# A change to a kernel

A Trainium2 kernel in Tile. Each change is traced through the code before it is run; then its result is given, and at the end why.

## The inputs

The reference program's inputs, by name, type and shape:

~~~text
x: float32 [6250, 256]
src: int32 [100000]
dst: int32 [100000]
edge_weight: float32 [100000]
L0_gnn_W: float32 [256, 256]
L0_gnn_b: float32 [256]
L0_mix_Wq: float32 [256, 256]
L0_mix_Wkv: float32 [512, 256]
L0_mix_Wproj: float32 [256, 256]
L0_mix_bproj: float32 [256]
L0_ffn_router_w: float32 [32, 256]
L0_ffn_router_b: float32 [32]
L0_ffn_W1: float32 [32, 256, 64]
L0_ffn_b1: float32 [32, 64]
L0_ffn_W2: float32 [32, 64, 256]
L0_ffn_b2: float32 [32, 256]
L1_gnn_W: float32 [256, 256]
L1_gnn_a_l: float32 [1, 4, 64]
L1_gnn_a_r: float32 [1, 4, 64]
L1_mix_kln_weight: float32 [8, 1, 32]
L1_mix_kln_bias: float32 [8, 1, 32]
L1_mix_vln_weight: float32 [8, 1, 32]
L1_mix_vln_bias: float32 [8, 1, 32]
L1_ffn_gate_w: float32 [256, 16]
L1_ffn_gate_b: float32 [16]
L1_ffn_w1: float32 [16, 256, 512]
L1_ffn_b1: float32 [16, 512]
L1_ffn_w2: float32 [16, 512, 256]
L1_ffn_b2: float32 [16, 256]
L1_ffn_gamma: float32 [256]
L1_ffn_beta: float32 [256]
~~~

## The kernel

This version passes the check below. Parts that the changes do not touch are left out, as marked.

~~~python
from contextlib import ExitStack
import concourse.bass as bass
import concourse.tile as tile
from concourse import mybir
from concourse.bass import ds
from concourse._compat import with_exitstack
F32 = mybir.dt.float32
I32 = mybir.dt.int32
U32 = mybir.dt.uint32
AF = mybir.ActivationFunctionType
OP = mybir.AluOpType
AX = mybir.AxisListType
PSUM = bass.MemoryType.PSUM
DVE = mybir.EngineType.DVE
PE = mybir.EngineType.PE
SP = mybir.EngineType.SP
P = 128
N = 6250
C = 256
E = 100000
NT = 49
LAST = N - (NT - 1) * P
CH = 7
EC = 782
GS = 256
NG = (E + NT * (GS - 1)) // GS
ES = NG * GS // P
NW = (E + GS - 1) // GS
# ... lines 29 to 34 stand in the diff
    return LAST if t == NT - 1 else P
@with_exitstack
def gps_kernel(ctx, tc, x, src, dst, edge_weight, g0_W, g0_b, m0_WqT, m0_WkvT, m0_WpT, m0_bp,
               f0_rwT, f0_rb, f0_W1, f0_b1, f0_W2, f0_b2, g1_W, g1_al, g1_ar,
               m1_kw, m1_kb, m1_vw, m1_vb, f1_gw, f1_gb, f1_w1, f1_b1, f1_w2, f1_b2,
               f1_gamma, f1_beta, out):
    nc = tc.nc
    cst = ctx.enter_context(tc.tile_pool(name="cst", bufs=1))
    iota = cst.tile([P, P], F32, name="iota")
    nc.gpsimd.iota(iota, pattern=[[1, P]], base=0, channel_multiplier=0,
                   allow_small_or_imprecise_dtypes=True)
    pcol = cst.tile([P, 1], F32, name="pcol")
    nc.gpsimd.iota(pcol, pattern=[[1, 1]], base=0, channel_multiplier=1,
                   allow_small_or_imprecise_dtypes=True)
    ident = cst.tile([P, P], F32, name="ident")
    nc.vector.tensor_scalar(ident, iota, pcol, None, op0=OP.is_equal)
    before = cst.tile([P, P], F32, name="before")
    nc.vector.tensor_scalar(before, iota, pcol, None, op0=OP.is_gt)
    ones = cst.tile([P, P], F32, name="ones")
    nc.vector.memset(ones, 1.0)
    eps = cst.tile([P, 1], F32, name="eps")
    nc.vector.memset(eps, LN_EPS)
    xs = cst.tile([P, NT, C], F32, name="xs")
    nc.vector.memset(xs[:, NT - 1, :], 0.0)
    def load_x():
# ... lines 60 to 62 left out
        nc.sync.dma_start(xs[:LAST, NT - 1, :], x[(NT - 1) * P:N, :])
    zero = cst.tile([P, 4 * C], F32, name="zero")
    nc.vector.memset(zero, 0.0)
    def weight(pool, w, name):
        t = pool.tile([P, w.shape[0] // P, w.shape[1]], F32, name=name)
        nc.sync.dma_start(t, w.rearrange("(c p) o -> p c o", p=P))
        return t
    def row(pool, b, name):
        n = b.shape[-1]
        t = pool.tile([1, n], F32, name=name)
        nc.sync.dma_start(t, bass.AP(tensor=b.tensor, offset=b.offset, ap=[[n, 1], [1, n]]))
        return t
    def spread(pool, b, name):
        t = pool.tile([P, C], F32, name=name)
        nc.sync.dma_start(t, bass.AP(tensor=b.tensor, offset=b.offset, ap=[[0, P], [1, C]]))
        return t
    def layernorm(pool, src_t, out_t, n):
        st = pool.tile([P, CH, 6], F32, name="ln_st")
# ... lines 81 to 83 left out
        for i in range(n):
            nc.vector.bn_stats(st[:, i, :], src_t[:, i, :])
            nc.vector.bn_aggr(mv[:, i, :], st[:, i, :])
        nc.scalar.activation(sd[:, :n], mv[:, :n, 1], AF.Sqrt, bias=eps)
        nc.vector.reciprocal(rs[:, :n], sd[:, :n])
        for i in range(n):
            nc.vector.tensor_scalar(out_t[:, i, :], src_t[:, i, :], mv[:, i, 0:1], rs[:, i:i + 1],
                                    op0=OP.subtract, op1=OP.mult)
    def transposed(pool, pps, t, name):
        p = pps.tile([P, 2, P], F32, name="tr")
        for c in range(2):
            nc.tensor.transpose(p[:, c, :], t[:, c * P:(c + 1) * P], ident)
        s = pool.tile([P, 2, P], F32, name=name)
        nc.scalar.copy(s, p)
        return s
    def affine(p, aT, w, brow):
        for c in range(2):
            nc.tensor.matmul(p, aT[:, c, :], w[:, c, :], start=c == 0, stop=False)
        nc.tensor.matmul(p, ones[0:1, :], brow, start=False, stop=True)
    def slots(pool, tmp, pps, bk, ncol, nb, gs, pad):
        cnt = pool.tile([P, nb], F32, name="s_cnt")
        for b in range(nb):
            eq = tmp.tile([P, ncol], F32, name="s_eq")
            nc.vector.tensor_scalar(eq, bk, float(b), None, op0=OP.is_equal, op1=OP.add,
# ... lines 108 to 110 left out
        nc.tensor.matmul(pp[:, 1, :], ones, cnt, start=True, stop=True)
        gi = pool.tile([P, 2, nb], I32, name="s_gi")
        nc.vector.tensor_scalar(gi[:, 0, :], pp[:, 1, :], float(gs - 1), None, op0=OP.add)
# ... lines 114 to 118 left out
        nc.vector.tensor_tensor_scan(gend, gn, gn, 0.0, op0=OP.add, op1=OP.bypass)
# ... lines 120 to 122 left out
        nc.vector.scalar_tensor_tensor(base[:, :nb], gbeg, float(gs), pp[:, 0, :],
                                       op0=OP.mult, op1=OP.add)
        nc.vector.tensor_scalar(base[:, :nb], base[:, :nb], -1.0, None, op0=OP.add)
        nc.vector.memset(base[:, nb:], float((pad or 0) - 1))
        pos = pool.tile([P, ncol], F32, name="s_pos")
        nc.vector.memset(pos, 0.0)
        for b in range(nb if pad is None else nb + 1):
            eq = tmp.tile([P, ncol], F32, name="s_eq")
            nc.vector.tensor_scalar(eq, bk, float(b), None, op0=OP.is_equal)
            sc = tmp.tile([P, ncol], F32, name="s_sc")
            nc.vector.tensor_tensor_scan(sc, eq, eq, 0.0, op0=OP.add, op1=OP.bypass)
            nc.vector.scalar_tensor_tensor(sc, sc, base[:, b:b + 1], eq, op0=OP.add, op1=OP.mult)
            nc.vector.tensor_add(pos, pos, sc)
        return pos, gbeg, gend
    def owners(pool, gend, nb, ng):
        gi = pool.tile([1, ng], F32, name="o_gi")
        nc.gpsimd.iota(gi, pattern=[[1, ng]], base=0, channel_multiplier=0,
                       allow_small_or_imprecise_dtypes=True)
        own = pool.tile([1, ng], F32, name="o_own")
        nc.vector.memset(own, 0.0)
        for b in range(nb - 1):
            nc.vector.scalar_tensor_tensor(own, gi, gend[0:1, b:b + 1], own,
                                           op0=OP.is_ge, op1=OP.add)
        return own
    def edge_sort(pool, tmp, pps):
# ... lines 148 to 154 left out
        ki = edges(dst, I32, NT * P)
        nc.vector.tensor_scalar(rec[:, :, 1], ki, float(NT * P - 1), None, op0=OP.min)
        hi = tmp.tile([P, EC], I32, name="e_int")
# ... lines 158 to 160 left out
        nc.vector.tensor_copy(rec[:, :, 0], edges(src, I32, 0))
        nc.vector.tensor_copy(rec[:, :, 2], edges(edge_weight, F32, 0.0))
        pos, _, _ = slots(pool, tmp, pps, bk, EC, NT, 1, E)
        tr = pool.tile([P, EC], I32, name="u_row")
        nc.vector.tensor_copy(tr, pos)
        table = tc.dram_tile([P * EC, 3], F32, name="u_table")
        for c in range(EC):
            st = nc.gpsimd.indirect_dma_start(
                out=table, out_offset=bass.IndirectOffsetOnAxis(ap=tr[:, c:c + 1], axis=0),
                in_=rec[:, c, :], in_offset=None)
            tc.declare_no_dep(st.ins, group="u_table", reason="every edge has a row of its own")
            tc.add_to_no_dep_group("u_table", st.ins)
        back = pool.tile([P, EC, 3], F32, name="u_back")
        nc.sync.dma_start(back, table.rearrange("(p c) w -> p c w", c=EC))
        for k, t in enumerate(sw):
            o = tmp.tile([P, EC], I32 if k < 2 else F32, name=f"u_o{k}")
            nc.vector.tensor_copy(o, back[:, :, k])
            nc.sync.dma_start(t.rearrange("(p c) -> p c", c=EC), o)
    def windows(pool, pps, key, shift, low, own, by, words):
        key = key[:NW * GS].rearrange("(w s) -> w s", s=GS)
        nb = NW // P
        rest = NW - nb * P
        kb = pool.tile([P, 3, nb + 1], I32, name="kb")
# ... lines 184 to 186 left out
        for k, (w0, s) in enumerate(((0, 0), (0, GS - 1), (1, 0))):
            n = NW - w0
            with nc.allow_non_contiguous_dma(reason="a word of each window"):
                nc.sync.dma_start(kb[:, k, :nb], key[w0:w0 + nb * P, s:s + 1].rearrange(
                    "(b p) o -> p (b o)", p=P))
                nc.sync.dma_start(kb[:n - nb * P, k, nb:], key[w0 + nb * P:NW, s:s + 1])
        ti = pool.tile([P, 3, nb + 1], I32, name="ti")
        nc.vector.tensor_scalar(ti, kb, shift, None, op0=OP.arith_shift_right)
        tf = pool.tile([P, 3, nb + 1], F32, name="tf")
        nc.vector.tensor_scalar(tf, ti, float(low), None, op0=OP.subtract)
        cd = pool.tile([P, 2, nb + 1], F32, name="cd")
        nc.vector.tensor_sub(cd, tf[:, 1:3, :], tf[:, 0:2, :])
        nc.vector.tensor_scalar(cd[:, 0, :], cd[:, 0, :], 1.0, None, op0=OP.add)
        nc.vector.tensor_scalar(cd[:, 1, :], cd[:, 1, :], -1.0, None, op0=OP.add)
        pw = pps.tile([P, 2, nb + 1], F32, name="pw")
        nc.tensor.matmul(pw[:, 0, :], before, cd[:, 0, :], start=True, stop=True)
        nc.tensor.matmul(pw[:, 1, :], ones, cd[:, 0, :], start=True, stop=True)
        tot = pool.tile([P, 2, nb + 1], F32, name="tot")
        nc.vector.tensor_copy(tot[:, 0, :], pw[:, 1, :])
        nc.vector.tensor_tensor_scan(tot[:, 1, :], tot[:, 0, :], tot[:, 0, :], 0.0,
                                     op0=OP.add, op1=OP.bypass)
# ... lines 208 to 212 left out
        nc.gpsimd.iota(gi, pattern=[[1, GP]], base=0, channel_multiplier=0,
                       allow_small_or_imprecise_dtypes=True)
        gc = pool.tile([P, GP // P], F32, name="gc")
        nc.gpsimd.iota(gc, pattern=[[P, GP // P]], base=0, channel_multiplier=1,
# ... lines 217 to 226 left out
        wb = pps.tile([P, GP // P, 2], F32, name="wb")
        for g in range(GP // P):
            for b in range(nb + 1):
                nc.tensor.matmul(wb[:, g, :], cmp[:, b, g * P:(g + 1) * P], od[:, :, b],
                                 start=b == 0, stop=False)
            nc.tensor.matmul(wb[:, g, :], ones[0:1, :], first, start=False, stop=True)
        wi = pool.tile([P, GP // P], I32, name="wi")
        nc.vector.tensor_scalar(wi, wb[:, :, 0], float(NW - 1), None, op0=OP.min)
        nt = pool.tile([P, GP // P], F32, name="nt")
        nc.vector.tensor_add(nt, wb[:, :, 1], gc)
        nc.vector.tensor_scalar(nt, nt, float(P), None, op0=OP.mult)
# ... lines 238 to 241 left out
        nc.vector.scalar_tensor_tensor(orow, wr, tf[0:1, 0, 0:1], gi[0:1, :], op0=OP.add, op1=OP.add)
        nc.vector.tensor_scalar(orow[:, :NG], orow[:, :NG], float(NT - 1), None, op0=OP.min)
        for t, n in zip(own, by):
            nc.vector.tensor_scalar(t, orow[:, :NG], float(n), None, op0=OP.mult)
        for g in range(GP // P):
            ts = slice(2 * g * P, min(2 * (g + 1) * P, ES))
            n = (ts.stop - ts.start) // 2
            def put(val, out):
                tp = pps.tile([P, 2, P], F32, name="tp", bufs=2)
                for j in range(2):
# ... lines 252 to 264 stand in the diff
        return v
    def expert_slots(name, ne, nk):
        ns = (N * nk + ne * (P - 1)) // P
        xs_d = tc.dram_tile([ns * P, C], F32, name=name + "_xs")
        ys_d = tc.dram_tile([ns * P, C], F32, name=name + "_ys")
        for j in range(0, ns, 4):
            n = min(4, ns - j)
# ... lines 272 to 278 stand in the diff
        val = [pool.tile([P, GS], F32, name=f"val{k}") for k in range(2)]
        nc.vector.tensor_copy(val[0], raw[0])
        nc.vector.tensor_scalar(val[1], raw[1], nt, None, op0=OP.subtract)
# ... lines 282 to 299 stand in the diff
        for t, a, pad in ((si, src, NT * P - 1), (di, dst, 0)):
            nc.vector.memset(t[rows_ // 32 * 32:, :], pad)
            nc.scalar.dma_start(t[:rows_, :], a[0:rows_ * SC].rearrange("(p c) -> p c", c=SC))
            nc.scalar.dma_start(t[rows_:rows_ + 1, :E - rows_ * SC],
                                a[rows_ * SC:E].rearrange("(o c) -> o c", o=1))
        nc.vector.tensor_scalar(si, si, LB, TAG, op0=OP.logical_shift_left, op1=OP.bitwise_or)
        key = tmp.tile([P, SC], F32, name="o_x")
        nc.vector.tensor_tensor(key.bitcast(I32), si, di, op=OP.bitwise_or)
        pint = pool.tile([P, 1], I32, name="o_p")
        nc.vector.tensor_copy(pint, pcol)
        bit = pool.tile([P, 8], I32, name="o_bit")
        for i in range(8):
            nc.vector.tensor_scalar(bit[:, i:i + 1], pint, i, 1, op0=OP.arith_shift_right,
                                    op1=OP.bitwise_and)
        sg = pool.tile([P, 8], F32, name="o_sg")
        nc.vector.tensor_scalar(sg, bit, -2.0, 1.0, op0=OP.mult, op1=OP.add)
# ... lines 316 to 318 left out
        def signed(x, i):
            y = tmp.tile([P, SC], F32, name="o_x")
            nc.vector.tensor_scalar(y, x, ch[:, i:i + 1], None, op0=OP.mult)
# ... lines 322 to 325 left out
        def step(x, h, flip=False, psum=False):
            y = tmp.tile([P, SC], F32, name="o_x")
            (a, b), (c, d) = halves(x, h), halves(y, h)
            if psum:
                e = pool.tile([P, SC // 2], F32, name="o_z").rearrange("p (n h) -> p n h", h=h)
                nc.scalar.copy(e, b)
# ... lines 332 to 339 left out
        def turned(x):
            p = pps.tile([P, SC], F32, name="o_t")
            for b in range(SC // P):
                s = slice(b * P, (b + 1) * P)
                nc.tensor.transpose(p[:, s], x[:, s], ident)
# ... lines 345 to 348 left out
            for j in reversed(range(k)):
                x = step(x, 1 << j)
        for k in range(7):
            x = turned(signed(x, k + 1))
            for j in reversed(range(k + 1)):
                x = step(x, 1 << j, psum=j == k)
            x = turned(x)
            for j in reversed(range(10)):
# ... lines 357 to 364 stand in the diff
    full = (P - 1) * EC
    with tc.tile_pool(name="c0", bufs=1) as cp, tc.tile_pool(name="c0p", bufs=1, space=PSUM) as cps:
        da = cp.tile([P, EC], I32, name="da")
        db = cp.tile([P, EC], I32, name="db")
        nc.vector.memset(da[P - 32:, :], 0)
        nc.vector.memset(db[P - 32:, :], N)
        nc.sync.dma_start(da[:P - 1, :], dst[0:full].rearrange("(p c) -> p c", c=EC))
        nc.sync.dma_start(da[P - 1:P, :E - 1 - full], dst[full:E - 1].rearrange("(o c) -> o c", o=1))
        nc.scalar.dma_start(db[:P - 1, :], dst[1:full + 1].rearrange("(p c) -> p c", c=EC))
        nc.scalar.dma_start(db[P - 1:P, :E - 1 - full], dst[full + 1:E].rearrange("(o c) -> o c", o=1))
        padi = cp.tile([1, 2, P * EC - E], I32, name="padi")
# ... lines 376 to 386 left out
        nc.vector.scalar_tensor_tensor(down, da, 0.0, db, op0=OP.add, op1=OP.is_gt, accum_out=nd)
        np_ = cps.tile([P, 1], F32, name="np")
        nc.tensor.matmul(np_, ones, nd, start=True, stop=True)
        ndi = cst.tile([1, 1], I32, name="ndi")
        nc.vector.tensor_copy(ndi, np_[0:1, :])
# ... lines 392 to 394 left out
    with tc.If(falls[0] > 0):
        with tc.tile_pool(name="u0", bufs=1) as up, tc.tile_pool(name="u0t", bufs=2) as ut, \
                tc.tile_pool(name="u0p", bufs=1, space=PSUM) as ups:
            edge_sort(up, ut, ups)
    with tc.tile_pool(name="l0", bufs=1) as lp:
        lo0 = lp.tile([P, ES], F32, name="lo0")
        wt0 = lp.tile([P, ES], F32, name="wt0")
        idx0 = lp.tile([P, ES], I32, name="idx0")
        agg = lp.tile([P, NT * C], F32, name="agg")
        xnT = lp.tile([P, 2, NT * P], F32, name="xnT")
        wq = weight(lp, m0_WqT, "wq")
        wkv = weight(lp, m0_WkvT, "wkv")
        wp = weight(lp, m0_WpT, "wp")
        bp = row(lp, m0_bp, "bp")
        with tc.tile_pool(name="w0", bufs=1) as wpl, tc.tile_pool(name="x0w", bufs=2) as xw, \
                tc.tile_pool(name="w0p", bufs=1, space=PSUM) as wps, \
                tc.tile_pool(name="x0p", bufs=2, space=PSUM) as xps:
            w0 = weight(wpl, g0_W, "w0")
            b0 = spread(wpl, g0_b, "b0")
            windows(wpl, wps, sw[1], 7, 0, [own0], [C], words0)
            for t0 in range(0, NT, CH):
                xn = agg[:, t0 * C:(t0 + CH) * C].rearrange("p (t c) -> p t c", c=C)
                layernorm(xw, xs[:, t0:t0 + CH, :], xn, CH)
                for i in range(CH):
                    t = t0 + i
                    r = rows(t)
                    p = xps.tile([P, 2, P], F32, name="tr")
                    for c in range(2):
                        nc.tensor.transpose(p[:, c, :], xn[:, i, c * P:(c + 1) * P], ident)
                    xT = xnT[:, :, t * P:(t + 1) * P]
                    nc.scalar.copy(xT, p)
# ... lines 426 to 429 left out
                    nc.scalar.copy(y, pr)
                    nc.sync.dma_start(xw_d[t * P:t * P + r, :], y[:r, :])
                nc.vector.tensor_copy(xn, b0[:, None, :].to_broadcast([P, CH, C]))
        with tc.tile_pool(name="g0w", bufs=4) as gw, \
                tc.tile_pool(name="g0p", bufs=2, space=PSUM) as gps:
            def linear_attention():
                with tc.tile_pool(name="m0", bufs=1) as mp, tc.tile_pool(name="m0w", bufs=2) as mw:
# ... lines 437 to 441 left out
                    def elu1(o, p, shape):
                        lo = mw.tile(shape, F32, name="elu_lo")
                        nc.vector.tensor_scalar(lo, p, 0.0, None, op0=OP.min)
                        ex = mw.tile(shape, F32, name="elu_ex")
                        nc.scalar.activation(ex, lo, AF.Exp)
                        nc.vector.scalar_tensor_tensor(o, p, 0.0, ex, op0=OP.max, op1=OP.add)
                    with tc.tile_pool(name="m0p", bufs=2, space=PSUM) as pps, \
                            tc.tile_pool(name="m0c", bufs=1, space=PSUM) as pcs:
                        cps = [pcs.tile([P, P + 1], F32, name=f"ctx{i}") for i in range(2)]
                        for t in range(NT):
# ... lines 452 to 456 left out
                            k = mw.tile([P, C], F32, name="k")
                            elu1(k, kv[:, :C], [P, C])
                            v1 = v1s[t % 3]
                            nc.scalar.copy(v1[:, :, :P], kv[:, C:].rearrange("p (h d) -> p h d", h=2))
# ... lines 461 to 469 left out
                    with tc.tile_pool(name="m0q", bufs=1, space=PSUM) as pps:
# ... lines 471 to 496 left out
            for g in range(NG):
                if g % 8 == 0:
                    off = group_values(own0, g, DVE, (NT - 1) * C)
                ps = gps.tile([P, C], F32, name="ps")
                for j in range(2):
# ... lines 502 to 504 left out
                    S = gw.tile([P, P], F32, name="S")
                    nc.vector.tensor_scalar(S, iota, lo0[:, t:t + 1], wt0[:, t:t + 1],
                                            op0=OP.is_equal, op1=OP.mult)
                    nc.tensor.matmul(ps, S, xg, start=j == 0, stop=j == 1)
                a = agg[:, ds(off[g % 8], C)]
                nc.vector.tensor_tensor(a, a, ps, op=OP.add)
# ... lines 511 to 516 left out
        for t0 in range(0, NT, CH):
            a = agg[:, t0 * C:(t0 + CH) * C]
            x_ = xs[:, t0:t0 + CH, :].rearrange("p t c -> p (t c)")
            nc.vector.scalar_tensor_tensor(x_, a, 0.0, x_, op0=OP.max, op1=OP.add)
    def experts(name, ne, nk, hid, w1_d, b1_d, w2_d, b2_d, rw_d, rb_d, ns, xs_d, ys_d, finish, beside=None):
        nc_f = (hid + P - 1) // P
        hp_ = min(hid, P)
        with tc.tile_pool(name=name, bufs=1) as fp, tc.tile_pool(name=name + "w", bufs=2) as fw:
            rw = weight(fp, rw_d, "rw")
# ... lines 526 to 533 left out
            top = fp.tile([P, NT, 8], F32, name="top")
            nc.vector.memset(top[:, NT - 1, :], 0.0)
            with tc.tile_pool(name=name + "p", bufs=2, space=PSUM) as pps:
                for t0 in range(0, NT, CH):
                    layernorm(fw, xs[:, t0:t0 + CH, :], xn[:, t0:t0 + CH, :], CH)
                    for t in range(t0, t0 + CH):
                        r = rows(t)
                        xT = transposed(fw, pps, xn[:, t, :], "xT")
                        lp = pps.tile([P, ne], F32, name="lp")
                        affine(lp, xT, rw, rb)
                        lg = fw.tile([P, ne], F32, name="lg")
                        nc.scalar.copy(lg, lp)
                        nc.vector.max(top[:r, t, :], lg[:r, :])
                        ti = fw.tile([P, 8], U32, name="ti")
                        nc.vector.max_index(ti[:r, :], top[:r, t, :], lg[:r, :])
                        nc.vector.tensor_copy(key[:r, :, t], ti[:r, :nk])
                pos, gbeg, gend = slots(fp, fw, pps, key.rearrange("p k t -> p (k t)"), nk * NT,
                                        ne, P, None)
                pi = fp.tile([P, nk * NT], I32, name="pi")
                nc.vector.tensor_copy(pi, pos)
                own = owners(fp, gend, ne, ns)
                owni = fp.tile([1, ns], I32, name="owni")
                nc.vector.tensor_copy(owni, own)
                ge = fp.tile([P, 2], F32, name="ge")
                for k, gg in enumerate((gbeg, gend)):
                    p1 = pps.tile([P, 1], F32, name="lp")
                    nc.tensor.matmul(p1[:ne], gg[0:1, :], ones[0:1, 0:1], start=True, stop=True)
                    nc.vector.tensor_copy(ge[:ne, k:k + 1], p1[:ne])
                ti_ = fp.tile([ne, ns], F32, name="tidx")
                nc.gpsimd.iota(ti_, pattern=[[1, ns]], base=0, channel_multiplier=0,
# ... lines 564 to 567 left out
                nc.vector.scalar_tensor_tensor(hot, ti_, ge[:ne, 0:1], late,
                                               op0=OP.is_ge, op1=OP.subtract)
            for k in range(nk):
                for t in range(NT):
                    r = rows(t)
                    st = nc.gpsimd.indirect_dma_start(
                        out=xs_d, in_=xn[:r, t, :], in_offset=None,
                        out_offset=bass.IndirectOffsetOnAxis(
                            ap=pi[:r, k * NT + t:k * NT + t + 1], axis=0))
                    tc.declare_no_dep(st.ins, group=name, reason="every token has rows of its own")
                    tc.add_to_no_dep_group(name, st.ins)
            if beside:
                beside()
            with tc.tile_pool(name=name + "q", bufs=2, space=PSUM) as pps, \
                    tc.tile_pool(name=name + "v", bufs=3) as fv:
                for i in range(ns):
                    if i % 8 == 0:
                        ex = group_values(owni, i, SP, ne - 1)
                    e = ex[i % 8]
                    w1 = fv.tile([P, 2, hid], F32, name="w1")
                    nc.sync.dma_start(w1, w1_d[ds(e, 1), :, :].rearrange("o (c p) f -> p (o c) f", p=P))
                    w2 = fv.tile([hp_, nc_f, C], F32, name="w2")
                    nc.sync.dma_start(w2, w2_d[ds(e, 1), :, :].rearrange("o (c p) f -> p (o c) f", p=hp_))
# ... lines 591 to 594 left out
                    hot_b = hot[:, i:i + 1].to_broadcast([ne, P])
                    for f in range(nc_f):
                        fs = slice(f * P, f * P + hp_)
                        for c in range(2):
                            nc.tensor.matmul(hpz[:, f, :], w1[:, c, fs], xT[:, c, :],
# ... lines 600 to 608 left out
                    nc.scalar.activation(y, yp, AF.Relu if nk == 1 else AF.Copy)
                    nc.scalar.dma_start(ys_d[i * P:(i + 1) * P, :], y)
            finish(fp, fw, xn, top, pi, ys_d)
    def finish0(fp, fw, xn, top, pi, ys_d):
        for t in range(NT):
            yg = fw.tile([P, C], F32, name="yg", bufs=4)
            gather(yg, ys_d, pi[:, t:t + 1])
            nc.vector.tensor_add(xs[:, t, :], xs[:, t, :], yg)
    def order1():
        with tc.tile_pool(name="e1", bufs=1) as ep, tc.tile_pool(name="e1t", bufs=3) as et, \
                tc.tile_pool(name="e1p", bufs=1, space=PSUM) as eps_:
# ... lines 620 to 630 stand in the diff
            w1 = weight(mp, g1_W, "g1w")
            al = spread(mp, g1_al, "al")
            ar = spread(mp, g1_ar, "ar")
            kw, kb, vw, vb = (spread(mp, a, n) for a, n in
                              ((m1_kw, "kw"), (m1_kb, "kb"), (m1_vw, "vw"), (m1_vb, "vb")))
            xn = mp.tile([P, NT, C], F32, name="xn")
            kvp = [pcs.tile([P, P], F32, name=f"kv{i}") for i in range(2)]
            kv_sb = mp.tile([P, 2, P], F32, name="kv_sb")
            nc.vector.memset(kv_sb, 0.0)
            for t0 in range(0, NT, CH):
                layernorm(mw, xs[:, t0:t0 + CH, :], xn[:, t0:t0 + CH, :], CH)
                xc = xn[:, t0:t0 + CH, :]
                for t in range(t0, t0 + CH):
                    r = rows(t)
                    xT = transposed(mw, pps, xn[:, t, :], "xT")
# ... lines 646 to 660 stand in the diff
                nc.vector.tensor_scalar(mean, mean, 1.0 / 32, None, op0=OP.mult)
                cen = mp.tile([P, CH * 8, 32], F32, name="cen")
                nc.vector.tensor_tensor(cen, x4, mean[:, :, None].to_broadcast([P, CH * 8, 32]),
                                        op=OP.subtract)
                sq = mp.tile([P, CH * 8, 32], F32, name="sq")
                nc.scalar.activation(sq, cen, AF.Square)
                sd = mw.tile([P, CH * 8], F32, name="sd")
                nc.vector.tensor_reduce(sd, sq, AX.X, OP.add)
                nc.scalar.activation(sd, sd, AF.Sqrt, scale=1.0 / 31)
                nc.vector.tensor_scalar(sd, sd, LN_EPS, None, op0=OP.add)
                nc.vector.reciprocal(sd, sd)
                nc.vector.tensor_tensor(cen, cen, sd[:, :, None].to_broadcast([P, CH * 8, 32]),
                                        op=OP.mult)
# ... lines 674 to 676 left out
                for o, w, b in ((kk, kw, kb), (vv, vw, vb)):
                    nc.vector.tensor_tensor(o, nrm, w[:, None, :].to_broadcast([P, CH, C]), op=OP.mult)
                    nc.vector.tensor_tensor(o, o, b[:, None, :].to_broadcast([P, CH, C]), op=OP.add)
                for i in range(CH):
                    r = rows(t0 + i)
                    for hh in range(2):
                        s = slice(hh * P, (hh + 1) * P)
                        nc.tensor.matmul(kvp[hh], kk[:r, i, s], vv[:r, i, s],
                                         start=t0 + i == 0, stop=t0 + i == NT - 1)
            for hh in range(2):
                for j in range(4):
                    b = slice(32 * j, 32 * j + 32)
                    nc.vector.tensor_scalar(kv_sb[b, hh, b], kvp[hh][b, b], 1.0 / N, None, op0=OP.mult)
            for t in range(NT):
                xT = transposed(mw, pps, xn[:, t, :], "xT")
                op = pps.tile([P, 2, P], F32, name="hp")
                for hh in range(2):
                    nc.tensor.matmul(op[:, hh, :], xT[:, hh, :], kv_sb[:, hh, :], start=True, stop=True)
# ... lines 695 to 790 stand in the diff
            nc.vector.reciprocal(den, den)
            for t in range(NT):
                av = accv[:, t, :C].rearrange("p (k d) -> p k d", k=4)
                nc.vector.tensor_tensor(av, av, den[:, t, :, None].to_broadcast([P, 4, 64]), op=OP.mult)
                nc.vector.tensor_add(xs[:, t, :], xs[:, t, :], accv[:, t, :C])
    def finish1(fp, fw, xn, top, pi, ys_d):
        gam = spread(fp, f1_gamma, "gam")
        bet = spread(fp, f1_beta, "bet")
        wt = fp.tile([P, 2, NT], F32, name="wt")
        df = fp.tile([P, NT], F32, name="df")
        nc.vector.tensor_sub(df, top[:, :, 1], top[:, :, 0])
        nc.scalar.activation(df, df, AF.Exp)
        nc.vector.tensor_scalar(wt[:, 0, :], df, 1.0, None, op0=OP.add)
        nc.vector.reciprocal(wt[:, 0, :], wt[:, 0, :])
        nc.vector.tensor_mul(wt[:, 1, :], df, wt[:, 0, :])
        for t0 in range(0, NT, CH):
            for t in range(t0, t0 + CH):
                for k in range(2):
                    yg = fw.tile([P, C], F32, name="yg", bufs=6)
                    gather(yg, ys_d, pi[:, k * NT + t:k * NT + t + 1])
                    nc.vector.scalar_tensor_tensor(xn[:, t, :], yg, wt[:, k, t:t + 1], xn[:, t, :],
                                                   op0=OP.mult, op1=OP.add)
            xc = xn[:, t0:t0 + CH, :]
            yn = fw.tile([P, CH, C], F32, name="yn")
            layernorm(fw, xc, yn, CH)
            nc.vector.tensor_tensor(yn, yn, gam[:, None, :].to_broadcast([P, CH, C]), op=OP.mult)
            nc.vector.tensor_tensor(yn, yn, bet[:, None, :].to_broadcast([P, CH, C]), op=OP.add)
            nc.vector.tensor_tensor(yn, yn, xs[:, t0:t0 + CH, :], op=OP.add)
            for t in range(t0, t0 + CH):
                r = rows(t)
                nc.sync.dma_start(out[t * P:t * P + r, :], yn[:r, t - t0, :])
# ... lines 822 to 833 left out
def _program(inputs):
# ... lines 835 to 838 left out
    for name in _INS:
# ... lines 840 to 846 left out
        args.append(nc.dram_tensor(f"in_{name}", a.shape, mybir.dt.from_np(a.dtype),
                                   kind="ExternalInput").ap())
    args.append(nc.dram_tensor("out_0", (N, C), F32, kind="ExternalOutput").ap())
# ... lines 850 to 857 left out
~~~

## The check

Each version is built for the chip and then run in the instruction-level simulator with its race detector on. The run must end, and the outputs must be finite and agree with the reference within bounds. A version can fail by a data race, a semaphore race, a deadlock, NaN or inf, wrong values, a read of memory that it has not written, or a refusal by the build. The simulator fills memory that was never written with NaN and refuses most reads of bytes that still belong to an earlier tile. Tile gives a tile its slot at its first write; tiles of one tag take their slots in the order in which the code first writes them, while other ready work may be reordered; a deadlock over slots is found when the kernel is built.

## Change 1, to the kernel above

~~~diff
--- before.py
+++ after.py
@@ -29,6 +29,8 @@
 GP = 512
 SC = 1024
 LB = 13
+GT = 32
+LOW = -3.0e38
 TAG = 1 << 30
 LN_EPS = 1e-5
 def rows(t):
@@ -252,13 +254,13 @@
                     nc.tensor.transpose(tp[:, j, :], val[:, j * P:(j + 1) * P], ident)
                 nc.scalar.copy(out[:, ts].rearrange("p (g j) -> p g j", j=2),
                                tp[:, :, :n].rearrange("p j g -> p g j"))
-            words(pool, wi[:, g:g + 1], nt[:, g:g + 1], put)
+            words(pool, wi[:, g:g + 1], nt[:, g:g + 1], put, g, n)
     def gather(o, tab, idx):
         nc.gpsimd.indirect_dma_start(
             out=o, out_offset=None, in_=tab,
             in_offset=bass.IndirectOffsetOnAxis(ap=idx, axis=0))
-    def group_values(t, g, engine, top):
-        n = min(8, t.shape[1] - g)
+    def group_values(t, g, engine, top, n=8):
+        n = min(n, t.shape[1] - g)
         _, v = nc.values_load_multi_w_load_instructions(
             t[0:1, g:g + n], engines=[engine], min_val=0, max_val=top,
             skip_runtime_bounds_check_because="a count of comparisons, scaled")
@@ -272,7 +274,7 @@
             nc.sync.dma_start(xs_d[j * P:(j + n) * P, :].rearrange("(p t) c -> p (t c)", p=P),
                               zero[:, :n * C])
         return ns, xs_d, ys_d
-    def words0(pool, wi, nt, put):
+    def words0(pool, wi, nt, put, g, n):
         raw = [pool.tile([P, GS], F32 if k == 2 else I32, name=f"raw{k}", bufs=2) for k in range(3)]
         for r, t in zip(raw, sw):
             gather(r, t.rearrange("(w s) -> w s", s=GS), wi)
@@ -282,18 +284,36 @@
         put(val[0], idx0)
         put(val[1], lo0)
         put(raw[2], wt0)
-    def words1(pool, wi, nt, put):
-        raw = pool.tile([P, GS], I32, name="raw", bufs=2)
-        gather(raw, srt1[:NW * GS].rearrange("(w s) -> w s", s=GS), wi)
+    def words1(pool, wi, nt, put, g, n):
+        view = srt1[:NW * GS].rearrange("(w s) -> w s", s=GS)
+        raw = pool.tile([P, GS + 1], I32, name="raw", bufs=2)
+        gather(raw[:, 1:], view, wi)
+        wb = pool.tile([P, 1], I32, name="wb", bufs=2)
+        nc.vector.tensor_scalar(wb, wi, -1.0, 0.0, op0=OP.add, op1=OP.max)
+        prev = pool.tile([P, GS], I32, name="prev", bufs=2)
+        gather(prev, view, wb)
+        nc.vector.tensor_copy(raw[:, 0:1], prev[:, GS - 1:])
         it = pool.tile([P, GS], I32, name="it", bufs=2)
-        nc.vector.tensor_scalar(it, raw, (1 << LB) - 1, None, op0=OP.bitwise_and)
-        is_ = pool.tile([P, GS], I32, name="is", bufs=2)
+        nc.vector.tensor_scalar(it, raw[:, 1:], (1 << LB) - 1, None, op0=OP.bitwise_and)
+        is_ = pool.tile([P, GS + 1], I32, name="is", bufs=2)
         nc.vector.tensor_scalar(is_, raw, LB, None, op0=OP.arith_shift_right)
         val = [pool.tile([P, GS], F32, name=f"val{k}") for k in range(2)]
         nc.vector.tensor_copy(val[0], it)
-        nc.vector.tensor_scalar(val[1], is_, nt, float(TAG >> LB), op0=OP.subtract, op1=OP.subtract)
+        nc.vector.tensor_scalar(val[1], is_[:, 1:], nt, float(TAG >> LB), op0=OP.subtract,
+                                op1=OP.subtract)
         put(val[0], idx1)
         put(val[1], lo1)
+        pen = pool.tile([P, GS], F32, name="pen", bufs=2)
+        nc.vector.tensor_tensor(pen, is_[:, 1:], is_[:, :GS], op=OP.is_equal)
+        nc.vector.tensor_scalar(pen, pen, 1.0, -LOW, op0=OP.subtract, op1=OP.mult)
+        sp = pool.tile([P, 2, 2], F32, name="sp", bufs=2)
+        nc.vector.tensor_copy(sp[:, 0, :], pen[:, ::P])
+        nc.vector.tensor_reduce(sp[:, 1, :], pen.rearrange("p (j s) -> p j s", j=2)[:, :, 1:],
+                                AX.X, OP.min)
+        g0 = g * P
+        nc.sync.dma_start(pen_d[g0 * GS:(g0 + n) * GS].rearrange("(g s) -> g s", s=GS), pen[:n, :])
+        for k, d in enumerate((q_d, sp_d)):
+            nc.sync.dma_start(d[2 * g0:2 * (g0 + n)].rearrange("(g j) -> g j", j=2), sp[:n, k, :])
     def edge_order(pool, tmp, pps, out):
         si, di = (tmp.tile([P, SC], F32, name="o_x").bitcast(I32) for _ in range(2))
         rows_ = E // SC
@@ -357,8 +377,11 @@
                 x = step(x, 1 << j, psum=j == 9)
         nc.sync.dma_start(out.rearrange("(p c) -> p c", c=SC), x.bitcast(I32))
     own0 = cst.tile([1, NG], I32, name="own0")
-    own1 = [cst.tile([1, NG], I32, name=f"own1_{i}") for i in range(3)]
+    own1 = [cst.tile([1, NG], I32, name=f"own1_{i}") for i in range(2)]
     srt1 = tc.dram_tile([P * SC], I32, name="srt1")
+    pen_d = tc.dram_tile([(ES + 1) * P], F32, name="pen_d")
+    q_d = tc.dram_tile([ES + 1], F32, name="q_d")
+    sp_d = tc.dram_tile([ES], F32, name="sp_d")
     xw_d = tc.dram_tile([N, C], F32, name="xw_d")
     sw = [tc.dram_tile([P * EC], dt, name=n) for n, dt in
           (("s_src", I32), ("s_dst", I32), ("s_wgt", F32))]
@@ -620,11 +643,19 @@
             edge_order(ep, et, eps_, srt1)
     experts("f0", 32, 1, 64, f0_W1, f0_b1, f0_W2, f0_b2, f0_rwT, f0_rb,
             *slots_f0, finish0, order1)
-    h_d = tc.dram_tile([N, C], F32, name="h_d")
-    hr_d = tc.dram_tile([N, 4], F32, name="hr_d")
+    CR = C + 4
+    h_d = tc.dram_tile([N, CR], F32, name="h_d")
     with tc.tile_pool(name="g1", bufs=1) as gp, ExitStack() as ctx_edge:
-        hlm = gp.tile([P, NT, 8], F32, name="hlm")
-        hr = gp.tile([P, NT, 4], F32, name="hr")
+        hl = gp.tile([P, NT, 4], F32, name="hl")
+        lo1 = gp.tile([P, ES], F32, name="lo1")
+        idx1 = gp.tile([P, ES], I32, name="idx1")
+        with tc.tile_pool(name="w1", bufs=1) as wpl, \
+                tc.tile_pool(name="w1p", bufs=1, space=PSUM) as wps:
+            windows(wpl, wps, srt1, LB + 7, TAG >> (LB + 7), own1, [4, CR], words1)
+            last = wpl.tile([1, P], F32, name="last")
+            nc.vector.memset(last, LOW)
+            nc.sync.dma_start(pen_d[ES * P:].rearrange("(o s) -> o s", o=1), last)
+            nc.sync.dma_start(q_d[ES:].rearrange("(o s) -> o s", o=1), last[:, 0:1])
         with tc.tile_pool(name="m1", bufs=1) as mp, tc.tile_pool(name="m1w", bufs=2) as mw, \
                 tc.tile_pool(name="m1p", bufs=2, space=PSUM) as pps, \
                 tc.tile_pool(name="m1c", bufs=1, space=PSUM) as pcs:
@@ -646,15 +677,15 @@
                     hp = pps.tile([P, C], F32, name="hp")
                     for c in range(2):
                         nc.tensor.matmul(hp, xT[:, c, :], w1[:, c, :], start=c == 0, stop=c == 1)
-                    h = mw.tile([P, C], F32, name="h")
+                    hh_ = mw.tile([P, CR], F32, name="h")
+                    h = hh_[:, :C]
                     nc.vector.tensor_scalar(h, hp, 0.0, None, op0=OP.min)
                     nc.vector.scalar_tensor_tensor(h, hp, 0.0, h, op0=OP.max, op1=OP.add)
-                    nc.sync.dma_start(h_d[t * P:t * P + r, :], h[:r, :])
-                    for a, o in ((al, hlm[:, t, 0:4]), (ar, hr[:, t, :])):
+                    for a, o in ((al, hl[:, t, :]), (ar, hh_[:, C:])):
                         pr = mw.tile([P, 4, 64], F32, name="pr")
                         nc.vector.tensor_mul(pr.rearrange("p k d -> p (k d)"), h, a)
                         nc.vector.tensor_reduce(o, pr, AX.X, OP.add)
-                    nc.sync.dma_start(hr_d[t * P:t * P + r, :], hr[:r, t, :])
+                    nc.sync.dma_start(h_d[t * P:t * P + r, :], hh_[:r, :])
                 x4 = xc.rearrange("p t (h d) -> p (t h) d", d=32)
                 mean = mw.tile([P, CH * 8], F32, name="mean")
                 nc.vector.tensor_reduce(mean, x4, AX.X, OP.add)
@@ -695,96 +726,150 @@
                 nc.vector.tensor_add(xn[:, t, :], xn[:, t, :], op.rearrange("p a b -> p (a b)"))
                 nc.vector.tensor_add(xs[:, t, :], xs[:, t, :], xn[:, t, :])
         gp2 = ctx_edge.enter_context(tc.tile_pool(name="g1e", bufs=1))
-        gmin = gp.tile([P, 1], F32, name="gmin")
-        lo1 = gp2.tile([P, ES], F32, name="lo1")
-        idx1 = gp2.tile([P, ES], I32, name="idx1")
-        with tc.tile_pool(name="w1", bufs=1) as wpl, tc.tile_pool(name="w1p", bufs=1, space=PSUM) as wps:
-            windows(wpl, wps, srt1, LB + 7, TAG >> (LB + 7), own1, [4, 8, C + 4], words1)
-        hre = gp2.tile([P, ES, 4], F32, name="hre")
-        mx = gp2.tile([P, NT * 4], F32, name="mx")
-        nc.vector.memset(mx, 0.0)
-        with tc.tile_pool(name="g1a", bufs=3) as gw, \
-                tc.tile_pool(name="g1ap", bufs=2, space=PSUM) as pps:
-            lm = gw.tile([P, 1], F32, name="lm")
-            nc.vector.tensor_reduce(lm, hr.rearrange("p t k -> p (t k)"), AX.X, OP.min)
-            lp = pps.tile([P, P], F32, name="lp")
-            nc.tensor.transpose(lp[0:1, :], lm, ident)
-            l1 = gw.tile([1, 1], F32, name="l1")
-            nc.vector.tensor_reduce(l1, lp[0:1, :], AX.X, OP.min)
-            lp = pps.tile([P, P], F32, name="lp")
-            nc.tensor.matmul(lp[:, 0:1], ones[0:1, :], l1, start=True, stop=True)
-            nc.vector.tensor_copy(gmin, lp[:, 0:1])
-            for g in range(NG):
-                if g % 8 == 0:
-                    off = group_values(own1[0], g, DVE, (NT - 1) * 4)
-                pm = pps.tile([P, 2, 4, P], F32, name="pm")
-                for j in range(2):
-                    t = 2 * g + j
-                    gather(hre[:, t, :], hr_d, idx1[:, t:t + 1])
-                    S = gw.tile([P, P], F32, name="S", bufs=4)
-                    nc.vector.tensor_scalar(S, iota, lo1[:, t:t + 1], None, op0=OP.is_equal)
-                    hs = gw.tile([P, 4], F32, name="hs", bufs=4)
-                    nc.vector.tensor_scalar(hs, hre[:, t, :], gmin, None, op0=OP.subtract)
-                    D = gw.tile([P, 4, P], F32, name="D", bufs=4)
-                    for k in range(4):
-                        nc.scalar.activation(D[:, k, :], ident, AF.Copy, scale=hs[:, k:k + 1])
-                    nc.tensor.matmul(pm[:, j].rearrange("p k e -> p (k e)"), S,
-                                     D.rearrange("p k e -> p (k e)"), start=True, stop=True)
-                mt = gw.tile([P, 4], F32, name="mt")
-                nc.vector.tensor_reduce(mt, pm.rearrange("p j k e -> p k j e"), AX.XY, OP.max)
-                a = mx[:, ds(off[g % 8], 4)]
-                nc.vector.tensor_tensor(a, a, mt, op=OP.max)
-            z = gw.tile([P, NT, 4], F32, name="z")
-            nc.vector.scalar_tensor_tensor(z, mx.rearrange("p (t k) -> p t k", k=4), gmin,
-                                           hlm[:, :, 0:4], op0=OP.add, op1=OP.add)
-            nc.vector.scalar_tensor_tensor(hlm[:, :, 4:8], z, 0.2, z, op0=OP.mult, op1=OP.max)
-        acc = gp2.tile([P, NT * (C + 4)], F32, name="acc")
+        acc = gp2.tile([P, NT * CR], F32, name="acc")
         nc.vector.memset(acc, 0.0)
-        hlmf = hlm.rearrange("p t k -> p (t k)")
+        hlf = hl.rearrange("p t k -> p (t k)")
         with tc.tile_pool(name="g1b", bufs=2) as gw, \
                 tc.tile_pool(name="g1bp", bufs=2, space=PSUM) as pps:
-            for g0 in range(0, NG, 4):
-                ng = min(4, NG - g0)
-                if g0 % 8 == 0:
-                    off = group_values(own1[2], g0, DVE, (NT - 1) * (C + 4))
-                    ofe = group_values(own1[1], g0, PE, (NT - 1) * 8)
-                nt = 2 * ng
+            def onehot(t0, m):
                 S = gw.tile([P, 8, P], F32, name="S")
-                ST = gw.tile([P, 8, P], F32, name="ST")
-                hg = gw.tile([P, 8, C], F32, name="hg")
-                hs = gw.tile([P, 8, C + 4], F32, name="hs")
-                pe = pps.tile([P, 8, 8], F32, name="pe")
-                for i in range(nt):
-                    t = 2 * g0 + i
-                    gather(hg[:, i, :], h_d, idx1[:, t:t + 1])
-                    nc.vector.tensor_scalar(S[:, i, :], iota, lo1[:, t:t + 1], None, op0=OP.is_equal)
-                for i0 in range(0, nt, 4):
-                    n = min(4, nt - i0)
-                    sp = pps.tile([P, 4, P], F32, name="sp")
-                    for i in range(n):
-                        nc.tensor.transpose(sp[:, i, :], S[:, i0 + i, :], ident)
-                    nc.scalar.copy(ST[:, i0:i0 + n, :], sp[:, :n, :])
-                for i in range(nt):
-                    nc.tensor.matmul(pe[:, i, :], ST[:, i, :],
-                                     hlmf[:, ds(ofe[(g0 + i // 2) % 8], 8)], start=True, stop=True)
-                z = gw.tile([P, 8, 4], F32, name="z")
-                nc.vector.tensor_add(z[:, :nt], hre[:, 2 * g0:2 * g0 + nt, :], pe[:, :nt, 0:4])
-                nc.vector.scalar_tensor_tensor(z[:, :nt], z[:, :nt], 0.2, z[:, :nt],
+                nc.vector.tensor_tensor(
+                    S[:, :m, :], iota[:, None, :].to_broadcast([P, m, P]),
+                    lo1[:, t0:t0 + m, None].to_broadcast([P, m, P]), op=OP.is_equal)
+                return S
+            def fetch(t0, n):
+                hg = []
+                for u in range(0, n, 8):
+                    h8 = gw.tile([P, 8, CR], F32, name="hg", bufs=8)
+                    for i in range(min(8, n - u)):
+                        t = t0 + u + i
+                        gather(h8[:, i, :], h_d, idx1[:, t:t + 1])
+                    hg.append(h8)
+                pe = pps.tile([P, GT, 4], F32, name="pe")
+                for u in range(0, n, 8):
+                    m = min(8, n - u)
+                    ofe = group_values(own1[0], (t0 + u) // 2, PE, (NT - 1) * 4, m // 2)
+                    S = onehot(t0 + u, m)
+                    ST = gw.tile([P, 8, P], F32, name="ST", bufs=1)
+                    for i0 in range(0, m, 4):
+                        w = min(4, m - i0)
+                        sp = pps.tile([P, 4, P], F32, name="sp", bufs=1)
+                        for i in range(w):
+                            nc.tensor.transpose(sp[:, i, :], S[:, i0 + i, :], ident)
+                        nc.scalar.copy(ST[:, i0:i0 + w, :], sp[:, :w, :])
+                    for i in range(m):
+                        nc.tensor.matmul(pe[:, u + i, :], ST[:, i, :], hlf[:, ds(ofe[i // 2], 4)],
+                                         start=True, stop=True)
+                np_ = n * 4
+                pen = gw.tile([P, P + 1], F32, name="pen")
+                nc.sync.dma_start(pen[:np_, :], bass.AP(
+                    tensor=pen_d.tensor, offset=pen_d.offset + t0 * P,
+                    ap=[[P, n], [0, 4], [1, P + 1]]))
+                qs = gw.tile([1, 2, GT + 1], F32, name="qs")
+                nc.sync.dma_start(qs[:, 0, :n + 1], q_d[t0:t0 + n + 1].rearrange("(o t) -> o t", o=1))
+                nc.sync.dma_start(qs[:, 1, :n], sp_d[t0:t0 + n].rearrange("(o t) -> o t", o=1))
+                return hg, pe, pen, qs
+            def weigh(t0, n, hg, pe, pen, qs, before_):
+                np_ = n * 4
+                z = gw.tile([P, GT, 4], F32, name="z")
+                for u in range(0, n, 8):
+                    m = min(8, n - u)
+                    nc.vector.tensor_tensor(z[:, u:u + m, :], hg[u // 8][:, :m, C:],
+                                            pe[:, u:u + m, :], op=OP.add)
+                nc.vector.scalar_tensor_tensor(z[:, :n], z[:, :n], 0.2, z[:, :n],
                                                op0=OP.mult, op1=OP.max)
-                nc.vector.tensor_sub(z[:, :nt], z[:, :nt], pe[:, :nt, 4:8])
-                nc.scalar.activation(hs[:, :nt, C:], z[:, :nt], AF.Exp)
-                for i in range(nt):
+                zT = pps.tile([P, P], F32, name="zT", bufs=1)
+                nc.tensor.transpose(zT[:np_, :], z.rearrange("p t k -> p (t k)")[:, :np_], ident)
+                def scans(ini):
+                    f = gw.tile([P, P], F32, name="fw")
+                    nc.vector.tensor_tensor_scan(f[:np_], pen[:np_, :P], zT[:np_], ini[0],
+                                                 op0=OP.add, op1=OP.max)
+                    r = gw.tile([P, P], F32, name="rv")
+                    nc.vector.tensor_tensor_scan(r[:np_, ::-1], pen[:np_, :0:-1], zT[:np_, ::-1],
+                                                 ini[1], op0=OP.add, op1=OP.max)
+                    return f, r
+                f, r = scans((LOW, LOW))
+                rw = pps.tile([P, 2, P], F32, name="rw", bufs=1)
+                nc.tensor.transpose(rw[0:1, 0, :np_], f[:np_, P - 1:P], ident[:np_, :np_])
+                nc.tensor.transpose(rw[0:1, 1, :np_], r[:np_, 0:1], ident[:np_, :np_])
+                st = gw.tile([1, 2, GT], F32, name="st")
+                nc.vector.tensor_add(st[:, 0, :n], qs[:, 0, :n], qs[:, 1, :n])
+                nc.vector.tensor_add(st[:, 1, :n], qs[:, 0, 1:n + 1], qs[:, 1, :n])
+                xr = gw.tile([1, GT + 1, 4], F32, name="xr")
+                yr = gw.tile([1, GT + 1, 4], F32, name="yr")
+                if before_ is None:
+                    nc.vector.memset(xr[:, 0, :], LOW)
+                else:
+                    nc.vector.tensor_copy(xr[:, 0, :], before_)
+                nc.vector.memset(yr[:, n, :], LOW)
+                ab = rw[0:1, :, :].rearrange("p a (t k) -> p a t k", k=4)
+                for k in range(4):
+                    nc.vector.tensor_tensor_scan(xr[:, 1:n + 1, k], st[:, 0, :n], ab[:, 0, :n, k],
+                                                 xr[:, 0, k:k + 1], op0=OP.add, op1=OP.max)
+                    nc.vector.tensor_tensor_scan(yr[:, :n, k][:, ::-1], st[:, 1, :n][:, ::-1],
+                                                 ab[:, 1, :n, k][:, ::-1], LOW,
+                                                 op0=OP.add, op1=OP.max)
+                cl = pps.tile([P, 8], F32, name="cl", bufs=1)
+                nc.tensor.transpose(cl[:np_, 0:1], xr[:, :n, :].rearrange("p t k -> p (t k)"),
+                                    ident[0:1, 0:1])
+                nc.tensor.transpose(cl[:np_, 1:2], yr[:, 1:n + 1, :].rearrange("p t k -> p (t k)"),
+                                    ident[0:1, 0:1])
+                ini = gw.tile([P, 2], F32, name="ini")
+                nc.vector.tensor_copy(ini[:np_], cl[:np_, 0:2])
+                f, r = scans((ini[:np_, 0:1], ini[:np_, 1:2]))
+                nc.vector.tensor_tensor(f[:np_], f[:np_], r[:np_], op=OP.max)
+                mT = pps.tile([P, P], F32, name="zT", bufs=1)
+                nc.tensor.transpose(mT[:, :np_], f[:np_, :], ident[:np_, :np_])
+                nc.vector.tensor_tensor(z[:, :n], z[:, :n],
+                                        mT[:, :np_].rearrange("p (t k) -> p t k", k=4),
+                                        op=OP.subtract)
+                for u in range(0, n, 8):
+                    m = min(8, n - u)
+                    nc.scalar.activation(hg[u // 8][:, :m, C:], z[:, u:u + m, :], AF.Exp)
+                if before_ is not None:
+                    sc = gw.tile([1, 3, 4], F32, name="sc")
+                    nc.vector.tensor_tensor(sc[:, 0, :], xr[:, 0, :], yr[:, 0, :], op=OP.max)
+                    nc.vector.tensor_tensor(sc[:, 0, :], xr[:, 0, :], sc[:, 0, :], op=OP.subtract)
+                    nc.vector.tensor_scalar(sc[:, 1, 0:1], qs[:, 0, 0:1], 0.0, None, op0=OP.is_equal)
+                    nc.scalar.activation(sc[:, 2, :], sc[:, 0, :], AF.Exp, scale=sc[:, 1, 0:1])
+                    nc.vector.tensor_scalar(sc[:, 2, :], sc[:, 2, :], 1.0, None, op0=OP.subtract)
+                    oh = gw.tile([1, P], F32, name="oh")
+                    nc.vector.tensor_scalar(oh, iota[0:1, :], lo1[0:1, t0:t0 + 1], None,
+                                            op0=OP.is_equal)
+                    nc.tensor.matmul(cl[:, 4:8], oh, sc[:, 2, :], start=True, stop=True)
+                    fc = gw.tile([P, 4], F32, name="fc")
+                    nc.vector.tensor_scalar(fc, cl[:, 4:8], 1.0, None, op0=OP.add)
+                    off = group_values(own1[1], t0 // 2, DVE, (NT - 1) * CR, 1)
+                    a = acc[:, ds(off[0], CR)]
                     nc.vector.tensor_tensor(
-                        hs[:, i, :C].rearrange("p (k d) -> p k d", k=4),
-                        hg[:, i, :].rearrange("p (k d) -> p k d", k=4),
-                        hs[:, i, C:, None].to_broadcast([P, 4, 64]), op=OP.mult)
-                for g in range(ng):
-                    ps = pps.tile([P, C + 4], F32, name="ps")
-                    for j in range(2):
-                        nc.tensor.matmul(ps, S[:, 2 * g + j, :], hs[:, 2 * g + j, :],
-                                         start=j == 0, stop=j == 1)
-                    a = acc[:, ds(off[(g0 + g) % 8], C + 4)]
-                    nc.vector.tensor_tensor(a, a, ps, op=OP.add)
+                        a[:, :C].rearrange("p (k d) -> p k d", k=4),
+                        a[:, :C].rearrange("p (k d) -> p k d", k=4),
+                        fc[:, :, None].to_broadcast([P, 4, 64]), op=OP.mult)
+                    nc.vector.tensor_tensor(a[:, C:], a[:, C:], fc, op=OP.mult)
+                return xr[:, n, :]
+            def gain(t0, n, hg):
+                for u in range(0, n, 8):
+                    m = min(8, n - u)
+                    h8 = hg[u // 8]
+                    off = group_values(own1[1], (t0 + u) // 2, DVE, (NT - 1) * CR, m // 2)
+                    S = onehot(t0 + u, m)
+                    v = h8[:, :m, :C].rearrange("p i (k d) -> p i k d", k=4)
+                    nc.vector.tensor_tensor(v, v, h8[:, :m, C:, None].to_broadcast([P, m, 4, 64]),
+                                            op=OP.mult)
+                    for g in range(m // 2):
+                        ps = pps.tile([P, CR], F32, name="ps")
+                        for j in range(2):
+                            nc.tensor.matmul(ps, S[:, 2 * g + j, :], h8[:, 2 * g + j, :],
+                                             start=j == 0, stop=j == 1)
+                        a = acc[:, ds(off[g], CR)]
+                        nc.vector.tensor_tensor(a, a, ps, op=OP.add)
+            chunks = [(t, min(GT, ES - t)) for t in range(0, ES, GT)]
+            held, most = fetch(*chunks[0]), None
+            for i, (t0, n) in enumerate(chunks):
+                ahead = fetch(*chunks[i + 1]) if i + 1 < len(chunks) else None
+                most = weigh(t0, n, *held, most)
+                gain(t0, n, held[0])
+                held = ahead
             accv = acc.rearrange("p (t c) -> p t c", c=C + 4)
             den = gw.tile([P, NT, 4], F32, name="den")
             nc.vector.tensor_scalar(den, accv[:, :, C:], 1e-16, None, op0=OP.add)
~~~

### Trace

1. Hunks in order.
 - Constants `GT`, `LOW`.
 - `words` gains `g, n`; `group_values` gains `n`.
 - `words1`: `raw` and `is` become `[P, 257]`; new `wb`, `prev`, `pen`, `sp`, and writes to `pen_d`, `q_d`, `sp_d`.
 - `own1` shrinks to two; three DRAM tiles are added.
 - `h_d` widens to `CR` = 260 and `hr_d` goes. `lo1`, `idx1` and `windows` move before `m1`; `last` is new.
 - `h` becomes `[P, CR]`; `hl` replaces `hlm`.
 - The edge stage is replaced by `onehot`, `fetch`, `weigh` and `gain`.

2. Sizes. NG = 112495 // 256 = 439, ES = 878, NW = 391. The calls to `words` have g = 0..3 with n = 128, 128, 128, 55. For g = 3, `pen_d[g0 * GS:(g0 + n) * GS]` ends at 439·256 = 112384 = ES·P, and `q_d` ends at 878. The tails `pen_d[ES * P:]` and `q_d[ES:]` come from `last`. Every byte is written. The last pen read starts at row 877 and takes 129 words, ending on index 112384, inside the tile.

3. Does `tensor_copy(raw[:, 0:1], prev[:, GS - 1:])` lose key bits? Keys are near 2^30, and the Trainium skill's VectorE page calls integers exact only below 2^24. Rounding, if there is any, is then to multiples of 128. The low 13 bits hold at most 6249, which would round to at most 6272, below 8192, so `arith_shift_right` by `LB` gives the same source. `it` reads only `raw[:, 1:]`, which the gather writes. Closed.

4. Does the penalty link the right slots? A window over two node tiles appears in groups (w, t-1) and (w, t). The q of the second compares window w-1's last key with w's first. A false carry reaches only slots of the other tile, whose one-hot row is zero. A real segment crossing windows lies in adjacent groups with q = 0. Surplus groups clamp the owner, but their tile base exceeds all keys, so nothing matches. The grouping holds.

5. Chunks: 27 of 32 columns, then t0 = 864 with n = 14, np_ = 56. In the last, u = 0 has m = 8 and u = 8 has m = 6, with `m // 2` = 4 and 3 offsets. `hg`, `S` and `z` are sliced to the written part. `pen[:np_, :0:-1]` takes indices 128..1, 128 values matching `zT[:np_, ::-1]`.

6. Slots. `hg` has 8 buffers: four for `held`, four for `ahead`. At i = 1 the fetch of chunk 2 takes chunk 0's slots, freed by `gain` of chunk 0, which precedes it. `pe`, `pen` and `qs` have two each, the same pattern. `zT` has one: `mT` depends on `f` of the second scans, the last readers of `zT`. `most` views the previous `xr`, copied within the next `weigh`, with two buffers. No cycle is found.

7. PSUM banks in `g1bp`: pe 2, ps 2, sp 1, zT 1, rw 1, cl 1 = 8. The `cl[:, 4:8]` matmul clears bits only, and nothing in that bank accumulates. It fits.

8. SBUF in bytes per partition. `cst`: xs 50176, zero 4096, four squares 2048, own tiles 5268, small ones, about 61700. `g1`: 784 + 3512 + 3512 = 7808. `acc`: 50960. `g1b`: S 8192, hg 66560, ST 4096, pen about 1088, qs 528, z, fw, rv 3072, st 512, xr and yr 2112, oh 1024, den 1568, small ones about 200, total about 88950. The sum is about 209400 against about 208 KiB. It fits narrowly.

9. Operands. `tensor_tensor_scan` takes one SBUF and one PSUM tensor, within the one-PSUM-input rule. `gain` multiplies `[P, m, 4, 64]`, three free dims. Transposes of `xr[:, :n, :]` use `ident[0:1, 0:1]` for K = 1. The pen DMA pairs a source `[n, 4, 129]` with `[np_, 129]`: equal counts, 16512 for n = 32, but different ranks. Whether the builder accepts that is not settled by the printed lines.

10. Chunk crossing. `weigh` runs before `gain` of its chunk. With q = 0, the factor is exp(xr0 - max(xr0, yr0)) on row `lo1[0, t0]` of the group's tile; otherwise scale 0 gives exp(0) = 1. Both C columns and the denominator are scaled. The mathematics agrees with a segment softmax. Each row has z ≤ max, so exp is at most 1.

11. Magnitudes. `pen` is 0 or (0 - 1)·3.0e38 = -3.0e38. The line `nc.vector.tensor_add(st[:, 0, :n], qs[:, 0, :n], qs[:, 1, :n])` adds q and the minimum of the other 127 penalties. Can both be -3.0e38? A source has about 16 edges, so sp is -3.0e38 for nearly every column, and q is so whenever a source starts at a column's first slot, dozens of times in 878. The sum -6.0e38 is beyond fp32's -3.4e38, so -inf is written into `st`. The same happens for `st[:, 1, :n]`; at the very end `q_d[ES]` = LOW meets sp of the last column, LOW since window 390 has a boundary at the padding if that is in the half, and otherwise other columns serve.

12. Does -inf become NaN? The next scan gives max(-inf + x, ab) with x finite or LOW, so `xr` and `yr` are finite. The first `scans((LOW, LOW))` also forms -inf inside `pen + LOW` and drops it in the max. Nothing multiplies it by 0: `sc` reads `xr`, `yr` and q, all finite. The output would therefore be finite and right if intermediate infinity is tolerated.

13. Weighing. Addressing, slots, banks and the recurrence close. The riskiest operand is the doubled `LOW`: a stored -inf in `st`, certain on every schedule from the early chunks. An infinity on the way is a failure of its own kind when the run inspects instruction results; if only outputs are inspected, the max removes it and the version passes. The forecast leans to the infinity in the `tensor_add` into `st`, with the unequal-rank pen DMA as a lesser risk.

Verdict before the run: it produces NaN or inf (chance of passing: 48 in 100).

### Result

The version produced NaN or inf.

~~~text
NonfiniteError: st_20864 has 2 nonfinite elements, 6.25%
~~~

## Trying a fix

Step 11 found it: 2 nonfinite elements at 6.25% make 32, one row of `st` for n = 32, where q and sp are both -3.0e38. A smaller `LOW` also mends the doubled sums inside the scans; changing only the additions into `st` would leave those.

~~~diff
--- before.py
+++ after.py
@@ -31,5 +31,5 @@
 LB = 13
 GT = 32
-LOW = -3.0e38
+LOW = -1.0e30
 TAG = 1 << 30
 LN_EPS = 1e-5
~~~

The deepest sum is q plus sp plus a `LOW` start, now -3.0e30, far inside fp32. Every scan takes the max with a finite score, so penalties do not pile up, and -1.0e30 still loses to any real score. The zero test on q is unchanged, and no tile or bank moves. The remaining risk is a second fault in the chunk carry or rescaling that the stop at `st` hid. Chance of passing: 83 in 100.

The patched version passed the check.

The run confirms that the stored overflow in `st` is gone and that the outputs agree with the reference; the patched version was not run on a chip. The patch cures the fault at its source, since every penalty, start value and tail uses `LOW`, so no other printed place needs mending. It gives up only unused size in the sentinel, and no overlap or part of the change. No run tested the sums inside the scans by themselves.

## Why change 1 failed

The rule is fp32's range, which the check applies to a stored intermediate as well as to the outputs. It reaches these lines through the size of `LOW`: one such term fits in fp32, two do not. Before the change no sentinel existed: the maximum started from zeros, over scores from which `gmin` had been subtracted.

By the code's arithmetic, each stored -inf goes only into a scan with `op1=OP.max` against finite values, which discards it. A chip would thus likely give right outputs; this was not run.

The trace in hindsight. The forecast was right. Steps 11 and 12 decided it and hold: one found the stored -inf, the other that the maximum removes it, so the failure hung on whether the check inspects intermediates. Step 13 left that open, and the message settles it: it does. The pen DMA with unequal ranks, doubted in steps 9 and 13, stands unchanged in the patched version and so is accepted. The narrow space sum of step 8 is settled the same way. Step 4's claim about surplus groups rested on left-out lines.

To carry over. When a change uses a huge finite number as minus infinity, add up how many such terms can meet in one stored sum and in the scan that follows, and compare each total with fp32's limit, even where a later maximum would discard the overflow.
